# A change to a kernel

A Trainium2 kernel in raw Bass. Each change is traced through the code before it is run; then its result is given, and at the end why.

## The inputs

From the reference program:

~~~python
kernel_name = 'mk_vit_tower_d2_tok_img512_r4_47bc6d'
~~~

The reference program's inputs, by name, type and shape:

~~~text
x: float32 [128, 3, 176, 208]
L0_tok_W: float32 [128, 768]
L0_tok_b: float32 [128]
L0_tok_cls_token: float32 [1, 1, 128]
L0_tok_pos_emb: float32 [1, 144, 1]
L0_attn_ln_w: float32 [128]
L0_attn_ln_b: float32 [128]
L0_attn_in_proj_w: float32 [768, 128]
L0_attn_in_proj_b: float32 [768]
L0_attn_conv_w: float32 [256, 1, 4]
L0_attn_conv_b: float32 [256]
L0_attn_delta_w: float32 [256, 128]
L0_attn_delta_b: float32 [256]
L0_attn_state_mix: float32 [256]
L0_attn_skip_scale: float32 [256]
L0_attn_out_proj_w: float32 [128, 256]
L0_attn_out_proj_b: float32 [128]
L0_ffn_mr_w: float32 [3, 128, 128]
L0_ffn_mr_b: float32 [3, 128]
L0_ffn_mv_w: float32 [3, 128, 128]
L0_ffn_mv_b: float32 [3, 128]
L0_ffn_mv_alpha: float32 [3]
L0_ffn_gate_w: float32 [128, 8]
L0_ffn_gate_b: float32 [8]
L0_ffn_e_w1: float32 [8, 128, 512]
L0_ffn_e_b1: float32 [8, 512]
L0_ffn_e_w2: float32 [8, 512, 128]
L0_ffn_e_b2: float32 [8, 128]
L0_ffn_ln1_g: float32 [128]
L0_ffn_ln1_b: float32 [128]
L0_ffn_ln2_g: float32 [128]
L0_ffn_ln2_b: float32 [128]
L0_ffn_ln3_g: float32 [128]
L0_ffn_ln3_b: float32 [128]
L1_attn_w_qkv: float32 [128, 384]
L1_attn_b_qkv: float32 [384]
L1_attn_w_out: float32 [128, 128]
L1_attn_b_out: float32 [128]
L1_ffn_Wg: float32 [128, 16]
L1_ffn_bg: float32 [16]
L1_ffn_We: float32 [16, 128, 128]
L1_ffn_be: float32 [16, 128]
~~~

## The kernel

This version passes the check below. Parts that the changes do not touch are left out, as marked.

~~~python
from contextlib import ExitStack
import numpy as np
import concourse.bass as bass
from concourse import mybir
F32 = mybir.dt.float32
I32 = mybir.dt.int32
BF16 = mybir.dt.bfloat16
ALU = mybir.AluOpType
ACT = mybir.ActivationFunctionType
AX_X = mybir.AxisListType.X
D = 128
PATCH = 16
# ... lines 13 to 15 left out
NPATCH = GW * GH
S = NPATCH + 1
IMGS = 4
T = IMGS * S
T2 = T // 2
G = 96
NG = T // G
E = 8
FF = 512
FC = FF // 128
BLK = 256
BR = 4
CB = BLK // 128
HEADS = 8
HD = D // HEADS
QH = 4
WIN = 32
QB = 16
NQB = S // QB
KW = 128
STARTS = (0, S - KW)
NWIN = len(STARTS)
QK = 2 * WIN + QB
UB = 4
NU = IMGS * NQB // UB
# ... lines 41 to 65 left out
def const_rows(images):
# ... lines 67 to 75 left out
    where, at = {}, 0
# ... lines 77 to 80 left out
def const_tiles():
# ... lines 82 to 98 left out
    where, at = {}, 0
# ... lines 100 to 103 left out
def build(nc, images, a):
    tokens, REGION, NB = sizes(images)
    ITERS = images // (2 * IMGS)
# ... lines 107 to 110 left out
    with ExitStack() as ctx:
        def sem(name):
            return ctx.enter_context(nc.semaphore(name))
        def sems(name):
            return [sem(f"{name}{s}") for s in range(2)]
        def sb(name, shape, dt=F32, where=ctx):
            return where.enter_context(nc.sbuf_tensor(name, shape, dt))
# ... lines 118 to 121 left out
        P = [[ctx.enter_context(nc.psum_tensor(f"psum{s}{k}", [128, 2, 512], F32)) for k in range(2)]
# ... lines 123 to 125 left out
        def two(ap):
            return ap.rearrange("p (g n) -> p g n", g=2)
# ... lines 128 to 137 left out
        def C(name):
            o, n = cw[name]
            return cst[:, o:o + n]
# ... lines 141 to 143 left out
        def V(name, k=0):
            o, n = COLS[name]
            return col[:, o + k:o + k + 1]
        def RR(name):
            o, n = ROWS[name]
            return row[:, o:o + n]
        slots = sb("slots", [G, ITERS * 4 * NG])
        weights = sb("weights", [G, ITERS * 4 * NG])
        out_rows = sb("out_rows", [G, ITERS * 4 * NG])
        chosen = sb("chosen", [G, E])
# ... lines 154 to 163 stand in the diff
        prep_act = sem("prep_act")
        prep_pe = sem("prep_pe")
        consts_ready = sem("consts_ready")
        held = {"sync": sem("held_sync"), "pool": sem("held_pool"), "tensor": sem("held_tensor")}
        def first(n):
            return isinstance(n, int) and n == 0
        def hold(eng, s, value):
            eng.wait_ge(s, value)
            eng.sem_inc(held["pool" if eng is nc.gpsimd else "sync"], 1)
# ... lines 173 to 203 left out
        pooled, pooled_ready = sb("pooled", [128, T // 2], F32, mem_a), sem("pooled_ready")
# ... lines 205 to 235 left out
        A0, A1, B0, B1 = P[0][0], P[0][1], P[1][0], P[1][1]
        def both(bank):
            return bank[:, :, 0:T2]
# ... lines 239 to 251 left out
        class Item:
            def __init__(self, n, s):
                self.n, self.s = n, s
            def upto(self, per, k):
                return per * (2 * self.n + self.s) + k
            def old(self, k):
                return not isinstance(self.n, int) or 2 * self.n + self.s >= k
# ... lines 259 to 297 left out
        def a_prep_vector(v):
# ... lines 299 to 348 left out
            v.sem_inc(consts_ready, 1)
# ... lines 350 to 353 left out
            v.sem_inc(consts_ready, 1)
# ... lines 355 to 364 left out
            v.sem_inc(consts_ready, 1)
# ... lines 366 to 372 left out
            v.sem_inc(consts_ready, 1)
        def a_prep_scalar(act):
            act.wait_ge(loaded, 16 * NLOADS)
            o, _ = COLS["state_mix"]
            nc.scalar.activation(decay[:], col[:, o:o + 2], ACT.Tanh, scale=0.5).then_inc(prep_act, 1)
            act.wait_ge(consts_ready, 3)
            nc.scalar.activation(alpha[:], alpha[:], ACT.Exp).then_inc(prep_act, 1)
        def a_prep_tensor(pe):
# ... lines 381 to 384 left out
            for k in range(3):
                last = nc.tensor.matmul(P[0][0][:, 0, 9 + k:10 + k], w_mv[:, k, :], V("ln1_b"), start=True, stop=True)
            last.then_inc(prep_pe, 1)
            pe.wait_ge(consts_ready, 1)
            for r in range(3):
                last = nc.tensor.transpose(A0[:, 0, r * D:(r + 1) * D], w_mr[:, r, :], C("ident"))
            last.then_inc(prep_pe, 1)
# ... lines 392 to 395 left out
            nc.tensor.matmul(A1[:, 1, 0:1], C("center"), tiny[:, 5:6], start=True, stop=True).then_inc(prep_pe, 1)
        def a_tensor(pe):
            a_prep_tensor(pe)
            pe.wait_ge(consts_ready, 4)
            def project(bank, w, src):
                for g in range(2):
                    last = nc.tensor.matmul(bank[:, g, 0:T2], w, two(src)[:, g, :], start=True, stop=True)
                return last
            def embed(x, bank):
                for g in range(2):
                    for k in range(KC):
                        last = nc.tensor.matmul(bank[:, g, 0:2 * NPATCH], w_tok[:, k, :],
                                                xin[x.s][:, k, g * 2 * NPATCH:(g + 1) * 2 * NPATCH],
                                                start=(k == 0), stop=(k == KC - 1))
                    last.then_inc(tok_done, 1)
            def unit_in(x, u, bank):
                project(bank, w_in[:, u, :], xn2[x.s][:]).then_inc(unit_done, 1)
            def out_proj(y, bank):
                pe.wait_ge(gated, y.upto(2, 2))
                for g in range(2):
                    for c in range(2):
                        last = nc.tensor.matmul(bank[:, g, 0:T2], w_out[:, c, :], two(acc[y.s][c][:])[:, g, :],
                                                start=(c == 0), stop=(c == 1))
                last.then_inc(out_done, 1)
            def pool_proj(r, src, bank):
                for g in range(2):
# ... lines 422 to 426 left out
                    last = nc.tensor.matmul(dst, w_mr[:, r, :], part, start=(r < 2), stop=(r != 1))
                return last
            def turn(z, bank):
# ... lines 430 to 432 left out
                for g in range(NG):
                    last = nc.tensor.matmul(logit_bank(bank)[:, g * E:(g + 1) * E], x2[z.s][:, g * G:(g + 1) * G],
                                            w_gate[:], start=True, stop=True)
                last.then_inc(turned, 1)
# ... lines 437 to 441 left out
                nc.tensor.matmul(dst, C("before")[0:G, :], picks[z.s][:], start=True, stop=False)
# ... lines 443 to 448 left out
            def step(x, y, z, w):
# ... lines 450 to 467 left out
                if z:
                    if w:
                        pe.wait_ge(route_step, w.upto(ROUTE, 16))
                    project(A1, w_mv[:, 1, :], x1[:]).then_inc(mv_done, 1)
                if x:
# ... lines 473 to 475 left out
                    project(A0, C("center"), h0[x.s][:]).then_inc(centered0, 1)
                if z:
                    project(B0, w_mv[:, 2, :], x1[:]).then_inc(mv_done, 1)
                if x:
# ... lines 480 to 482 left out
                    project(B1, C("mean"), sq[:]).then_inc(variance0, 1)
# ... lines 484 to 487 left out
                if z:
                    pe.wait_ge(mixed, z.upto(3, 3))
                    project(A1, C("center"), pre[:]).then_inc(centered3, 1)
                if y:
# ... lines 492 to 494 left out
                    project(B1, C("center"), h1[y.s][:]).then_inc(centered1, 1)
                if z:
                    pe.wait_ge(squared3, z.upto(1, 1))
                    project(B0, C("mean"), sqf[:]).then_inc(variance3, 1)
# ... lines 499 to 503 left out
                if y:
# ... lines 505 to 507 left out
                    project(A0, C("mean"), sqf[:]).then_inc(variance1, 1)
# ... lines 509 to 551 left out
        def a_scalar(act):
            a_prep_scalar(act)
            act.wait_ge(consts_ready, 4)
            def unit_out(x, u, bank):
                act.wait_ge(unit_done, x.upto(8, u + 1))
                half = u not in DRIVE
                nc.scalar.activation(two(unit[x.s][u][:]), both(bank), ACT.Tanh,
                                     bias=(in_half if half else in_bias)[:, u:u + 1], scale=0.5 if half else 1.0
                                     ).then_inc(unit_act, 1)
            def unit_proj(x, u, bank):
                act.wait_ge(unit_done, x.upto(8, u + 1))
                nc.scalar.activation(two(zproj[x.s][PROJ.index(u)][:]), both(bank), ACT.Identity,
                                     bias=in_bias[:, u:u + 1])
# ... lines 565 to 660 left out
        def a_vector(v):
# ... lines 662 to 696 left out
            def step(x, y, z, w):
# ... lines 698 to 728 left out
                if x:
                    v.wait_ge(rstd0, x.upto(2, 1))
                    v.tensor_tensor(two(xn2[x.s][:]), both(A0), two(rb[:]), ALU.mult).then_inc(normed, 1)
                    v.wait_ge(rstd0, x.upto(2, 2))
                    v.tensor_tensor(two(xn1[x.s][:]), both(A0), two(ra[:]), ALU.mult).then_inc(normed, 1)
# ... lines 734 to 742 left out
                if y:
                    v.wait_ge(rstd1, y.upto(1, 1))
                    v.tensor_tensor(two(x0[:]), both(B1), two(rf[:]), ALU.mult).then_inc(pool_step, 1)
                    v.wait_ge(pool_step, y.upto(3, 1))
                    p2 = x0[:].rearrange("p (n k) -> p n k", k=2)
                    v.tensor_reduce(pool2[:], p2, AX_X, ALU.add).then_inc(pool_step, 1)
# ... lines 749 to 799 left out
        def route_first(v, z, bank):
# ... lines 801 to 806 left out
            v.tensor_reduce(top1[s][:], logit[s][:], AX_X, ALU.max).then_inc(route_step, 1)
            route_after(v, z, 2)
            v.tensor_tensor(cand[s][:], logit[s][:], over_e(top1[s][:]), ALU.is_equal).then_inc(route_step, 1)
        def route_best(v, z, src, pick, k):
# ... lines 811 to 815 left out
            v.tensor_reduce(best[s][:], cand[s][:], AX_X, ALU.max).then_inc(route_step, 1)
            route_after(v, z, k + 2)
            v.tensor_tensor(pick[s][:], cand[s][:], over_e(best[s][:]), ALU.is_equal).then_inc(route_step, 1)
        def route_mask(v, z):
# ... lines 820 to 824 left out
            v.tensor_reduce(top2[s][:], lmask[s][:], AX_X, ALU.max).then_inc(route_step, 1)
# ... lines 826 to 858 left out
        def route_weights(v, z):
            s = z.s
            def at(choice):
                return weights[:, bass.DynSlice(z.n * 4 * NG + s * 2 * NG + choice * NG, NG)]
            v.wait_ge(wexp_done, z.upto(2, 2))
            v.reciprocal(at(0), wsum[s][:]).then_inc(route_step, 1)
            route_after(v, z, 22)
            v.tensor_tensor(at(1), wexp[s][:], at(0), ALU.mult).then_inc(route_step, 1)
# ... lines 867 to 920 left out
        loaded_c, c_ready, bias_done = sem("loaded_c"), sem("c_ready"), sem("bias_done")
# ... lines 922 to 925 left out
        TB = [P[s][0][:, 0, 0:BLK] for s in range(2)]
        YB = [P[s][0][:, 0, BLK:2 * BLK] for s in range(2)]
# ... lines 928 to 937 left out
        def b_sync(sp):
# ... lines 939 to 941 left out
            for e in range(E + 1):
                if e < E:
                    n = sp.value_load(tails[0:1, e:e + 1], min_val=0, max_val=tokens)
                    at = bass.DynSlice(n + e * REGION, BLK)
                else:
                    at = slice(E * REGION, E * REGION + BLK)
# ... lines 948 to 953 left out
            def load(b):
# ... lines 955 to 963 left out
                sp.dma_start(w_blk[b.q][:], a["w_exp"][bass.DynSlice(e * 128, 128), :]).then_inc(w_landed[b.q], 16)
# ... lines 965 to 978 left out
        def b_tensor(pe):
# ... lines 980 to 982 left out
            nc.tensor.matmul(YB[0][:, 0:E], C("ones")[0:G, :], chosen[:], start=True, stop=True).then_inc(count_done, 1)
            def turn_in(b):
# ... lines 985 to 987 left out
                for c in range(CB):
                    last = nc.tensor.transpose(TB[b.s][:, c * 128:(c + 1) * 128], rows_in[b.q][:, c, :], C("ident"))
                last.then_inc(in_turned[b.s], 1)
# ... lines 991 to 998 left out
            def outputs(b):
                for t in range(CB):
                    for c in range(FC):
                        if t == 0:
                            pe.wait_ge(hid_ready[b.s], FC * b.k + c + 1)
                        last = nc.tensor.matmul(YB[b.s][:, t * 128:(t + 1) * 128],
# ... lines 1005 to 1007 left out
                last.then_inc(y_done[b.s], 1)
# ... lines 1009 to 1015 left out
            nc.tensor.matmul(TB[1][:, 0:1], w_att[:], V("v_b"), start=True, stop=True).then_inc(bias_done, 1)
            pe.wait_ge(table_ready, 1)
            pe.wait_ge(c_ready, 1)
# ... lines 1019 to 1026 left out
        def b_scalar(act):
            act.preload_act_table(ACT.Gelu_apprx_tanh)
            def block(b):
                for c in range(FC):
# ... lines 1031 to 1033 left out
                    nc.scalar.activation(hid[b.s][:, c, :], HB[b.s][c % HK], ACT.Gelu_apprx_tanh,
                                         bias=w_blk[b.q][:, FF + FC * D + c:FF + FC * D + c + 1]
# ... lines 1036 to 1041 left out
        def b_vector(v):
            n = [0]
            def chain(ins):
                n[0] += 1
                ins.then_inc(table_step, 1)
                v.wait_ge(table_step, n[0])
# ... lines 1048 to 1055 left out
            chain(v.tensor_tensor_scan(ends[:], ones_e[:], nblk[:], 0.0, ALU.mult, ALU.add))
            blk = R("blk")[0:1, :]
            chain(v.tensor_tensor(past[:], blk.unsqueeze(2).to_broadcast([1, NB, E]),
                                  ends[0:1, :].unsqueeze(1).to_broadcast([1, NB, E]), ALU.is_ge))
            chain(v.tensor_reduce(blk_e[:], past[:], AX_X, ALU.add))
            chain(v.tensor_tensor(past[:], past[:], nblk[0:1, :].unsqueeze(1).to_broadcast([1, NB, E]), ALU.mult))
            chain(v.tensor_reduce(blk_done[:], past[:], AX_X, ALU.add))
            chain(v.tensor_tensor(blk_done[:], blk, blk_done[:], ALU.subtract))
            chain(v.tensor_scalar(blk_done[:], blk_done[:], float(BLK), None, ALU.mult))
            chain(v.scalar_tensor_tensor(out=blk_done[:], in0=blk_e[:], scalar=float(REGION), in1=blk_done[:],
                                         op0=ALU.mult, op1=ALU.add))
            chain(v.tensor_scalar(table[:, 0:NB], blk_done[:], float(E * REGION), None, ALU.min))
            v.tensor_scalar(table[:, NB:2 * NB], blk_e[:], float(E - 1), None, ALU.min).then_inc(table_ready, 1)
            v.wait_ge(bias_done, 1)
            v.tensor_tensor(att_bias[:], TB[1][:, 0:1], V("attn_b"), ALU.add).then_inc(c_ready, 1)
# ... lines 1071 to 1081 stand in the diff
            chain(v.tensor_tensor(over[:, 1:E, 0], shift[:, 1:E], shift[:, 0:E - 1], ALU.subtract))
            chain(v.tensor_scalar(out_rows[:], slots[:], shift[0:G, 0:1], None, ALU.add))
            for e in range(1, E):
                chain(v.tensor_scalar(moved[:], slots[:], float(e * REGION), over[0:G, e:e + 1, 0], ALU.is_ge, ALU.mult))
                chain(v.tensor_tensor(out_rows[:], out_rows[:], moved[:], ALU.add))
            v.sem_inc(out_rows_step, 1)
# ... lines 1088 to 1109 left out
        PH = 2 * HD
        NT = D // PH
        NI = IMGS
        RING = 3
        def pair_c(name, shape, dt=F32):
            return pair(name, shape, dt, mem_c)
        def one_c(name, shape, dt=F32):
            return sb(name, shape, dt, mem_c)
        def ring_c(name, shape, dt=F32):
            return [sb(f"{name}{k}", shape, dt, mem_c) for k in range(RING)]
        h1c, x2c = pair_c("h1c", [128, T]), pair_c("x2c", [128, T])
        ycho, ysum = pair_c("ycho", [G, 2 * NG, D]), one_c("ysum", [G, NG, D])
        prec, x3 = one_c("prec", [128, T]), one_c("x3", [128, T])
# ... lines 1123 to 1131 stand in the diff
        att = one_c("att", [128, T])
        means = one_c("means", [128, NI])
        l16, c16, p16 = (one_c(name, [NI, E2]) for name in ("l16", "c16", "p16"))
        m16, b16, g16, gdiag = one_c("m16", [NI, 1]), one_c("b16", [NI, 1]), one_c("g16", [NI, 1]), one_c("gdiag", [NI, NI])
        pick_i, gate_bc = one_c("pick_i", [NI, 1], I32), one_c("gate_bc", [128, NI])
        wsel, outs = one_c("wsel", [128, IMGS, D + 1]), pair_c("outs", [128, T])
        h_landed, gathered = sems("h_landed"), sems("gathered")
        place_ready, ysum_step, moe_done, prec_ready = sem("place_ready"), sem("ysum_step"), sem("moe_done"), sem("prec_ready")
# ... lines 1140 to 1146 stand in the diff
        norm5_pe, norm5_act, xm_ready, means_ready = sem("norm5_pe"), sem("norm5_act"), sem("xm_ready"), sem("means_ready")
        router_done, pick_step, pick_exp, gate_done = sem("router_done"), sem("pick_step"), sem("pick_exp"), sem("gate_done")
        gate_ready, wsel_landed, last_done = sem("gate_ready"), sem("wsel_landed"), sem("last_done")
        out_step, out_stored = sem("out_step"), sems("out_stored")
        zeroed = sem("zeroed")
        HEAD = 3
        PICK = 9
# ... lines 1154 to 1159 stand in the diff
            return lambda ap: ap.rearrange("p (b k q) -> p b k q", k=QK // QB, q=QB)[:, c, lo:hi:step, :]
        def pv_bank():
            return VB[:, 0:UB * PH].rearrange("p (b j q) -> p b j q", b=UB, j=2)
        def sum_bank():
            return VB[:, UB * PH:UB * PH + UB * QB].rearrange("p (b q) -> p b q", b=UB)
        def blocks(u):
            return [((u * UB + b) // NQB, (u * UB + b) % NQB) for b in range(UB)]
        def key_range(qb):
            return slice(first_key(qb), first_key(qb) + QK)
        def in_window(qb):
            at = first_key(qb) - STARTS[window(qb)]
            return slice(at, at + QK)
        def at_edge(u):
            near = [b for b, (m, qb) in enumerate(blocks(u)) if qb * QB < WIN or S - (qb + 1) * QB < WIN]
# ... lines 1174 to 1176 left out
        class Single:
            def __init__(self, t):
                self.t = t
            def upto(self, per, k):
                return per * self.t + k
            def old(self, k):
                return not isinstance(self.t, int) or self.t >= k
# ... lines 1184 to 1204 left out
        def c_sync(sp):
# ... lines 1206 to 1219 left out
            def store(x):
                hold(sp, out_step, x.upto(IMGS + 1, IMGS + 1))
# ... lines 1222 to 1228 left out
                    store(z)
            c_steps(sp, step)
            for s in range(2):
                sp.wait_ge(out_stored[s], 16 * ITERS)
        def c_pool(pool):
# ... lines 1234 to 1278 stand in the diff
            for s in range(2):
                pe.wait_ge(rows_out_ready[s], NB // 2)
            def project(bank, w, src):
                for g in range(2):
                    last = nc.tensor.matmul(bank[:, g, 0:T2], w, two(src)[:, g, :], start=True, stop=True)
                return last
            def centre(bank, x, src):
                for g in range(2):
                    last = nc.tensor.matmul(bank[:, g, 0:T2], C("center"), src[:, x.half(g)], start=True, stop=True)
                return last
            def moe(x, bank):
                pe.wait_ge(ysum_step, x.upto(2, 2))
                for g in range(NG):
                    last = nc.tensor.transpose(bank[:, g // 3, (g % 3) * G:(g % 3 + 1) * G], ysum[:, g, :],
                                               C("ident")[0:G, 0:G])
                last.then_inc(moe_done, 1)
            def query_or_key(x, k, bank):
                for g in range(2):
                    last = nc.tensor.matmul(bank[:, g, 0:T2].rearrange("p (m n) -> p m n", m=2),
                                            w_qkv[:, k * D:(k + 1) * D], xq[:, 2 * g:2 * g + 2, :],
                                            start=True, stop=True)
                last.then_inc((q_done, k_done)[k], 1)
            def values_in(x, r, bank):
                for w in range(UB):
                    m, j = (r * UB + w) // NWIN, (r * UB + w) % NWIN
                    last = nc.tensor.matmul(bank[0:KW, 0, w * D:(w + 1) * D],
                                            xq[:, m, STARTS[j]:STARTS[j] + KW], w_qkv[:, 2 * D:3 * D],
                                            start=True, stop=True)
                last.then_inc(val_done, 1)
            def scores(x, u):
                if u >= 2 or (u == 0 and x.old(1)):
# ... lines 1310 to 1323 stand in the diff
                near = at_edge(u)
                if near:
                    mid = mask(near, 1, QK // QB - 1)
                    nc.tensor.matmul(mid(bank), ident_h[:], mid(part), start=False, stop=False)
                ends = mask(slice(0, UB), 0, QK // QB, QK // QB - 1)
                nc.tensor.matmul(ends(bank), ident_h[:], ends(part), start=False, stop=True).then_inc(scores_done, 1)
            def turn(x, u):
                if u or x.old(1):
                    pe.wait_ge(ext_ready, x.upto(NU, u))
                pe.wait_ge(ex_ready, x.upto(NU, u + 1))
                for b in range(UB):
                    done = nc.tensor.transpose(XB[0:KW, b * 128:(b + 1) * 128], ex[u][:, b, :], C("ident"))
                done.then_inc(ext_done, 1)
            def values(x, u):
                need = max(m * NWIN + window(qb) for m, qb in blocks(u)) // UB
                if u in (0, 4):
                    pe.wait_ge(val_ready, x.upto(NV, need + 1))
                if u or x.old(1):
                    pe.wait_ge(head_step, x.upto(HEAD * NU, HEAD * u))
                pe.wait_ge(ext_ready, x.upto(NU, u + 1))
                for j in range(2):
                    for t in range(NT):
                        at = slice(t * PH, (t + 1) * PH)
# ... lines 1347 to 1350 left out
                while b < UB:
# ... lines 1352 to 1355 left out
                    for t in range(NT):
                        at = slice(t * PH, (t + 1) * PH)
# ... lines 1358 to 1369 left out
            def last_layer(x, bank):
                pe.wait_ge(wsel_landed, x.upto(16 * IMGS, 16 * IMGS))
                for m in range(IMGS):
                    last = nc.tensor.matmul(bank[:, m // 2, (m % 2) * S:(m % 2 + 1) * S], wsel[:, m, 0:D],
                                            four(xm[:])[:, m, :], start=True, stop=True)
                last.then_inc(last_done, 1)
            def step(v, w, x, y, z):
                if x:
                    pe.wait_ge(xq_ready, x.upto(1, 1))
                    query_or_key(x, 0, A1)
# ... lines 1380 to 1385 left out
                if x:
                    pe.wait_ge(val_ready, x.upto(NV, 1))
                    query_or_key(x, 1, A0)
                if y:
                    turn(y, 8)
# ... lines 1391 to 1397 stand in the diff
                if x:
                    scores(x, 1)
                if z:
                    gates(z, A0)
                if x:
                    scores(x, 2)
                if y:
                    pe.wait_ge(att_ready, y.upto(NU, NU))
                    if x:
                        pe.wait_ge(val_ready, x.upto(NV, 2))
                    project(A1, w_att[:], att[:]).then_inc(proj_done, 1)
# ... lines 1409 to 1413 left out
                if y:
                    pe.wait_ge(h3_ready, y.upto(1, 1))
                    centre(A1, y, h3).then_inc(norm5_pe, 1)
# ... lines 1417 to 1419 left out
                if y:
                    if z:
                        pe.wait_ge(out_step, z.upto(IMGS + 1, IMGS))
                    pe.wait_ge(norm5_act, y.upto(3, 1))
                    project(A0, C("mean"), sq5[:]).then_inc(norm5_pe, 1)
# ... lines 1425 to 1429 left out
                if w:
                    if y:
                        pe.wait_ge(xm_ready, y.upto(1, 1))
                    elif x:
                        pe.wait_ge(val_ready, x.upto(NV, 2))
                    pe.wait_ge(prec_ready, w.upto(1, 1))
                    project(A1, C("center"), prec[:]).then_inc(norm3_pe, 1)
# ... lines 1437 to 1439 left out
                if w:
# ... lines 1441 to 1445 left out
                    project(A0, C("mean"), sq3[:]).then_inc(norm3_pe, 1)
# ... lines 1447 to 1457 left out
                if w:
                    pe.wait_ge(h2_ready, w.upto(1, 1))
                    centre(A1, w, h2).then_inc(norm4_pe, 1)
# ... lines 1461 to 1463 left out
                if w:
# ... lines 1465 to 1467 left out
                    project(A0, C("mean"), sq4[:]).then_inc(norm4_pe, 1)
# ... lines 1469 to 1480 left out
        def c_scalar(act):
            act.preload_act_table_set("natural_log_exp_and_others")
            act.wait_ge(c_ready, 2)
            act.wait_ge(zeroed, 1)
            def square(x, dst, bank, pe_done, done):
                act.wait_ge(pe_done, x.upto(2, 1))
                nc.scalar.activation(two(dst[:]), both(bank), ACT.Square).then_inc(done, 1)
            def inverse_root(x, dst, bank, pe_done, done):
                act.wait_ge(pe_done, x.upto(2, 2))
                nc.scalar.activation(two(dst[:]), both(bank), ACT.Ln, bias=eps_col[:, 0:1]).then_inc(done, 1)
                act.wait_ge(done, x.upto(3, 2))
# ... lines 1492 to 1499 stand in the diff
                    act.wait_ge(scores_done, x.upto(NU, 0))
                nc.scalar.activation(two_two(keys[:]), both(bank).rearrange("p g (m n) -> p g m n", m=2),
                                     ACT.Identity, bias=V("k_b")).then_inc(k_ready, 1)
            def value(x, r, bank):
                act.wait_ge(val_done, x.upto(NV, r + 1))
                if x.old(1):
                    act.wait_ge(pv_done, x.upto(NU, last_use(r) + 1 - NU))
                nc.scalar.activation(val[:, r * UB:(r + 1) * UB, :].rearrange("p w d -> p (w d)"),
                                     bank[0:KW, 0, :], ACT.Copy).then_inc(val_ready, 1)
            def exps(x, u):
                if x.old(1):
                    act.wait_ge(ext_done, x.upto(NU, u + 1 - NU))
                act.wait_ge(min_ready, x.upto(NU, u + 1))
# ... lines 1513 to 1516 left out
            def turned(x, u):
                if u >= RING or x.old(1):
                    act.wait_ge(pv_done, x.upto(NU, u + 1 - RING))
                act.wait_ge(ext_done, x.upto(NU, u + 1))
# ... lines 1521 to 1573 left out
        def c_vector(v):
            v.wait_ge(out_rows_step, 1)
            for s in range(2):
                v.wait_ge(block_stored[s], 16 * (NB // 2))
            for u in range(NU):
                last = v.memset(ex[u][:], 0.0)
            last.then_inc(zeroed, 1)
            def row_numbers(x):
                if x.old(2):
# ... lines 1583 to 1594 stand in the diff
                v.wait_ge(pv_done, x.upto(NU, u + 1))
                v.reciprocal(inv[:], sum_bank()).then_inc(head_step, 1)
                v.tensor_scalar(half[:], pv_bank()[:, :, 0, :], parity[:, 0:1], None, ALU.mult).then_inc(head_step, 1)
            def heads(x, u):
                v.wait_ge(head_step, x.upto(HEAD * NU, HEAD * u + 2))
                v.scalar_tensor_tensor(out=one_head[:], in0=pv_bank()[:, :, 1, :], scalar=parity[:, 1:2], in1=half[:],
                                       op0=ALU.mult, op1=ALU.add).then_inc(head_step, 1)
                v.wait_ge(head_step, x.upto(HEAD * NU, HEAD * u + 3))
                v.tensor_tensor(att[:, u * UB * QB:(u + 1) * UB * QB].rearrange("p (b q) -> p b q", b=UB),
                                one_head[:], inv[:], ALU.mult).then_inc(att_ready, 1)
            def residual(x):
                v.wait_ge(out_step, x.upto(IMGS + 1, IMGS))
                v.tensor_tensor(outs[x.s][:], outs[x.s][:], h3[:, x.s * T:(x.s + 1) * T], ALU.add).then_inc(out_step, 1)
            def last_layer(x, bank):
                v.wait_ge(gate_ready, x.upto(1, 1))
                v.wait_ge(last_done, x.upto(1, 1))
                if x.old(2):
                    v.wait_ge(out_stored[x.s], 16 * x.n)
                for m in range(IMGS):
# ... lines 1614 to 1616 left out
            def step(v_, w, x, y, z):
                if v_:
                    row_numbers(v_)
                if w:
                    v.wait_ge(moe_done, w.upto(1, 1))
                    v.wait_ge(h_landed[w.s], 32 * w.n + 32)
                    v.tensor_tensor(two(prec[:]), both(A0), two(x2c[w.s][:]), ALU.add).then_inc(prec_ready, 1)
                if y:
# ... lines 1625 to 1630 stand in the diff
                    heads(y, 7)
                if x:
                    minimum(x, 0)
                if z:
                    pick_gate(v, z)
# ... lines 1636 to 1643 left out
                if y:
                    v.wait_ge(proj_done, y.upto(1, 1))
                    v.scalar_tensor_tensor(out=two(h3[:, y.s * T:(y.s + 1) * T]), in0=both(A1), scalar=att_bias[:, 0:1],
                                           in1=two(h2[:, y.s * T:(y.s + 1) * T]), op0=ALU.add, op1=ALU.add).then_inc(h3_ready, 1)
# ... lines 1648 to 1655 left out
                if y:
                    v.wait_ge(norm5_act, y.upto(3, 3))
                    v.tensor_tensor(two(xm[:]), both(A1), two(r5[:]), ALU.mult).then_inc(xm_ready, 1)
# ... lines 1659 to 1664 left out
                if y:
                    v.wait_ge(xm_ready, y.upto(1, 1))
                    v.tensor_reduce(means[:], four(xm[:]), AX_X, ALU.add).then_inc(means_ready, 1)
                if x:
                    minimum(x, 5)
                if w:
                    v.wait_ge(norm3_act, w.upto(3, 3))
                    v.scalar_tensor_tensor(out=two(x3[:]), in0=both(A1), scalar=V("ln3_g"), in1=two(r3[:]),
# ... lines 1673 to 1675 left out
                if w:
                    v.wait_ge(x3_ready, w.upto(1, 1))
                    v.scalar_tensor_tensor(out=h2[:, w.s * T:(w.s + 1) * T], in0=x3[:], scalar=V("ln3_b"), in1=h1c[w.s][:],
                                           op0=ALU.add, op1=ALU.add).then_inc(h2_ready, 1)
                if x:
                    heads(x, 3)
# ... lines 1682 to 1689 stand in the diff
                    heads(x, 4)
                    minimum(x, 7)
                if w:
                    v.wait_ge(norm4_act, w.upto(3, 3))
                    if w.old(1):
                        v.wait_ge(val_done, w.upto(NV, 0))
                    v.tensor_tensor(two_two(xq[:]), both(A1).rearrange("p g (m n) -> p g m n", m=2),
                                    two(r4[:]).rearrange("p g (m n) -> p g m n", m=2), ALU.mult).then_inc(xq_ready, 1)
            c_steps(v, step)
        def pick_expert(v, x):
# ... lines 1700 to 1705 left out
            v.tensor_reduce(m16[:], l16[:], AX_X, ALU.max).then_inc(pick_step, 1)
# ... lines 1707 to 1710 left out
            v.tensor_reduce(b16[:], c16[:], AX_X, ALU.max).then_inc(pick_step, 1)
            settled(4)
            v.tensor_scalar(b16[:], b16[:], -1.0, float(E2), ALU.mult, ALU.add).then_inc(pick_step, 1)
            settled(5)
            v.tensor_copy(pick_i[:], b16[:]).then_inc(pick_step, 1)
            v.tensor_tensor(l16[:], l16[:], m16[:].to_broadcast([NI, E2]), ALU.subtract).then_inc(pick_step, 1)
        def pick_gate(v, x):
# ... lines 1718 to 1720 left out
            v.tensor_scalar(gdiag[:], C("ident")[0:NI, 0:NI], g16[:, 0:1], None, ALU.mult).then_inc(pick_step, 1)
# ... lines 1722 to 1801 left out
~~~

## The check

Each version is built for the chip and then run in the instruction-level simulator with its race detector on. The run must end, and the outputs must be finite and agree with the reference within bounds. A version can fail by a data race, a semaphore race, a deadlock, NaN or inf, wrong values, a read of memory that it has not written, or a refusal by the build. The simulator fills memory that was never written with NaN and refuses most reads of bytes that still belong to an earlier tile.

## Change 1, to the kernel above

~~~diff
--- before.py
+++ after.py
@@ -154,10 +154,10 @@
         table = sb("table", [1, 2 * NB], I32)
         tails = sb("tails", [1, E], I32)
         w_qkv, w_att, w_g = sb("w_qkv", [128, 3 * D]), sb("w_att", [128, D]), sb("w_g", [128, E2])
-        q_neg, att_bias = sb("q_neg", [128, 1]), sb("att_bias", [128, 1])
+        att_bias = sb("att_bias", [128, 1])
         band, ident_h = sb("band", [128, cw["band"][1]], BF16), sb("ident_h", [128, 128], BF16)
         parity, pair_ones = sb("parity", [128, 2]), sb("pair_ones", [KW, 2, 2 * HD])
-        quad = sb("quad", [128, QH])
+        quad, q_scale, q_bias = (sb(n, [128, QH]) for n in ("quad", "q_scale", "q_bias"))
         place = [sb(f"place{s}", [G, 2 * NG], I32) for s in range(2)]
         loaded = sem("loaded")
         prep = sem("prep")
@@ -1071,11 +1071,13 @@
             v.tensor_copy(band[:], C("band"))
             v.tensor_copy(ident_h[:], C("ident"))
             v.tensor_reduce(parity[:], C("head_rows").rearrange("p (t j) -> p j t", j=2), AX_X, ALU.add)
-            v.tensor_reduce(quad[:], C("head_rows").rearrange("p (t j) -> p j t", j=QH), AX_X, ALU.add)
+            chain(v.tensor_reduce(quad[:], C("head_rows").rearrange("p (t j) -> p j t", j=QH), AX_X, ALU.add))
+            chain(v.tensor_scalar(q_scale[:], quad[:], -float(HD) ** -0.5, None, ALU.mult))
+            chain(v.tensor_scalar(q_bias[:], q_scale[:], V("q_b"), None, ALU.mult))
             for j in range(2):
                 v.memset(pair_ones[:, j, j * HD:(j + 1) * HD], 1.0)
-                v.memset(pair_ones[:, j, (1 - j) * HD:(2 - j) * HD], 0.0)
-            v.tensor_scalar(q_neg[:], V("q_b"), -float(HD) ** -0.5, None, ALU.mult).then_inc(c_ready, 1)
+                last = v.memset(pair_ones[:, j, (1 - j) * HD:(2 - j) * HD], 0.0)
+            last.then_inc(c_ready, 1)
             chain(v.tensor_tensor(shift[:], ends[:], nblk[:], ALU.subtract))
             chain(v.tensor_scalar(shift[:], shift[:], float(BLK), None, ALU.mult))
             chain(v.tensor_tensor(shift[:], shift[:], R("first"), ALU.subtract))
@@ -1123,9 +1125,8 @@
         sq3, r3, sq4, r4, sq5, r5 = (one_c(name, [128, T]) for name in ("sq3", "r3", "sq4", "r4", "sq5", "r5"))
         h2, h3, xm = one_c("h2", [128, 2 * T]), one_c("h3", [128, 2 * T]), one_c("xm", [128, T])
         xq, keys = one_c("xq", [128, IMGS, S]), one_c("keys", [128, IMGS, S])
-        qs = pair_c("qs", [128, T])
         val = one_c("val", [KW, IMGS * NWIN, D])
-        qdiag = ring_c("qdiag", [128, UB, QH, QB])
+        qdiag = one_c("qdiag", [128, IMGS * NQB, QH, QB])
         ex = [one_c(f"ex{u}", [128, UB, KW]) for u in range(NU)]
         smin, ex_t = ring_c("smin", [128, UB]), ring_c("ex_t", [KW, UB, 128])
         inv, half, one_head = (one_c(name, [128, UB, QB]) for name in ("inv", "half", "one_head"))
@@ -1140,7 +1141,7 @@
         norm3_pe, norm3_act, x3_ready, h2_ready = sem("norm3_pe"), sem("norm3_act"), sem("x3_ready"), sem("h2_ready")
         norm4_pe, norm4_act, xq_ready = sem("norm4_pe"), sem("norm4_act"), sem("xq_ready")
         q_done, k_done, q_ready, k_ready = sem("q_done"), sem("k_done"), sem("q_ready"), sem("k_ready")
-        val_done, val_ready, qdiag_ready = sem("val_done"), sem("val_ready"), sem("qdiag_ready")
+        val_done, val_ready = sem("val_done"), sem("val_ready")
         scores_done, min_ready, ex_ready = sem("scores_done"), sem("min_ready"), sem("ex_ready")
         ext_done, ext_ready, pv_done = sem("ext_done"), sem("ext_ready"), sem("pv_done")
         head_step, att_ready, proj_done, h3_ready = sem("head_step"), sem("att_ready"), sem("proj_done"), sem("h3_ready")
@@ -1154,6 +1155,10 @@
         C_LAG = 4
         C_LEAD = 6
         S0, S1, XB, VB = P[1][0][:, 0, :], P[1][0][:, 1, :], P[1][1][:, 0, :], P[1][1][:, 1, :]
+        def stripe(j):
+            return qdiag[:, :, j, :].rearrange("p (g n) q -> p g n q", g=2)
+        def by_block(bank):
+            return both(bank).rearrange("p g (n q) -> p g n q", q=QB)
         def score_bank(u):
             return (S0, S1)[u % 2][:, 0:UB * QK]
         def mask(c, lo, hi, step=1):
@@ -1234,45 +1239,18 @@
             for s in range(2):
                 pool.wait_ge(block_stored[s], 16 * (NB // 2))
             pool.wait_ge(c_ready, 2)
-            def gather(x, ks):
-                if ks[0] == 0:
-                    hold(pool, place_ready, x.upto(1, 1))
-                    if x.old(2):
-                        hold(pool, moe_done, x.upto(1, -1))
-                for k in ks:
+            def gather(x):
+                hold(pool, place_ready, x.upto(1, 1))
+                if x.old(2):
+                    hold(pool, ysum_step, x.upto(2, -2))
+                for k in range(2 * NG):
                     pool.indirect_dma_start(
                         out=ycho[x.s][:, k, :], out_offset=None, in_=expert_out[:, :],
                         in_offset=bass.IndirectOffsetOnAxis(ap=place[x.s][:, k:k + 1], axis=0)
                     ).then_inc(gathered[x.s], 16)
-            def weighted_sum(x):
-                pool.wait_ge(gathered[x.s], 16 * 2 * NG * (x.n + 1))
-                w = weights[:, bass.DynSlice(x.n * 4 * NG + x.s * 2 * NG, 2 * NG)]
-                pool.tensor_tensor(ycho[x.s][:], ycho[x.s][:], w.unsqueeze(2).to_broadcast([G, 2 * NG, D]), ALU.mult
-                                   ).then_inc(ysum_step, 1)
-                pool.wait_ge(ysum_step, x.upto(2, 1))
-                if x.old(1):
-                    pool.wait_ge(moe_done, x.upto(1, 0))
-                pool.tensor_tensor(ysum[:], ycho[x.s][:, 0:NG, :], ycho[x.s][:, NG:, :], ALU.add
-                                   ).then_inc(ysum_step, 1)
-            def diagonal(x, u):
-                if u == 0:
-                    pool.wait_ge(q_ready, x.upto(1, 1))
-                if u >= RING or x.old(1):
-                    pool.wait_ge(scores_done, x.upto(NU, u + 1 - RING))
-                pool.tensor_tensor(
-                    qdiag[u % RING][:],
-                    qs[x.s][:, u * UB * QB:(u + 1) * UB * QB].rearrange("p (b q) -> p b q", b=UB).unsqueeze(2)
-                    .to_broadcast([128, UB, QH, QB]),
-                    quad[:].unsqueeze(1).unsqueeze(3).to_broadcast([128, UB, QH, QB]),
-                    ALU.mult).then_inc(qdiag_ready, 1)
             def step(v, w, x, y, z):
-                for u in range(NU):
-                    if x:
-                        diagonal(x, u)
-                    if v and u:
-                        gather(v, range(3 * (u - 1) // 2, 3 * u // 2))
                 if v:
-                    weighted_sum(v)
+                    gather(v)
             c_steps(pool, step)
         def c_tensor(pe):
             pe.wait_ge(c_ready, 2)
@@ -1310,14 +1288,15 @@
                     pe.wait_ge(ex_ready, x.upto(NU, u - 1 if u else 0))
                 if u == 0:
                     pe.wait_ge(k_ready, x.upto(1, 1))
-                pe.wait_ge(qdiag_ready, x.upto(NU, u + 1))
-                pe.sem_inc(held["tensor"], 1)
+                    pe.wait_ge(q_ready, x.upto(QH, QH))
+                if u != 1:
+                    pe.sem_inc(held["tensor"], 1)
                 bank = score_bank(u)
                 for b, (m, qb) in enumerate(blocks(u)):
                     for t in range(HEADS // QH):
                         at = slice(t * QH * HD, (t + 1) * QH * HD)
                         nc.tensor.matmul(bank[at, b * QK:(b + 1) * QK],
-                                         qdiag[u % RING][at, b, :, :].rearrange("p j q -> p (j q)"),
+                                         qdiag[at, u * UB + b, :, :].rearrange("p j q -> p (j q)"),
                                          keys[at, m, key_range(qb)], start=(b == 0), stop=False)
                 b0 = (u * UB) % NQB
                 part = band[:, b0 * QK:(b0 + UB) * QK]
@@ -1391,7 +1370,6 @@
                     values(y, 7)
                 if x:
                     scores(x, 0)
-                    pe.wait_ge(q_ready, x.upto(1, 1))
                     values_in(x, 1, A1)
                 if y:
                     values(y, 8)
@@ -1492,8 +1470,11 @@
                 nc.scalar.activation(dst[:], dst[:], ACT.Exp, scale=-0.5).then_inc(done, 1)
             def query(x, bank):
                 act.wait_ge(q_done, x.upto(1, 1))
-                nc.scalar.activation(two(qs[x.s][:]), both(bank), ACT.Identity, bias=q_neg[:, 0:1],
-                                     scale=-float(HD) ** -0.5).then_inc(q_ready, 1)
+                if x.old(1):
+                    act.wait_ge(scores_done, x.upto(NU, 0))
+                for j in range(QH // 2):
+                    nc.scalar.activation(stripe(j), by_block(bank), ACT.Identity, bias=q_bias[:, j:j + 1],
+                                         scale=q_scale[:, j:j + 1]).then_inc(q_ready, 1)
             def key(x, bank):
                 act.wait_ge(k_done, x.upto(1, 1))
                 if x.old(1):
@@ -1583,12 +1564,36 @@
                     v.wait_ge(gathered[x.s], 16 * 2 * NG * x.n)
                 v.tensor_copy(place[x.s][:], out_rows[:, bass.DynSlice(x.n * 4 * NG + x.s * 2 * NG, 2 * NG)]
                               ).then_inc(place_ready, 1)
+            def queries(x, bank):
+                v.wait_ge(q_done, x.upto(1, 1))
+                if x.old(1):
+                    v.wait_ge(scores_done, x.upto(NU, 0))
+                for j in range(QH // 2, QH):
+                    v.tensor_scalar(stripe(j), by_block(bank), q_scale[:, j:j + 1], q_bias[:, j:j + 1], ALU.mult, ALU.add
+                                    ).then_inc(q_ready, 1)
             def minimum(x, u):
                 if u >= RING or x.old(1):
                     v.wait_ge(ex_ready, x.upto(NU, u + 1 - RING))
                 v.wait_ge(scores_done, x.upto(NU, u + 1))
                 v.tensor_reduce(smin[u % RING][:], score_bank(u).rearrange("p (b k) -> p b k", b=UB), AX_X, ALU.min
                                 ).then_inc(min_ready, 1)
+            def weight(x, choice, k):
+                at = choice * NG + k
+                return weights[:, bass.DynSlice(x.n * 4 * NG + x.s * 2 * NG + at, 1)]
+            def first_choice(x):
+                v.wait_ge(gathered[x.s], 16 * 2 * NG * (x.n + 1))
+                for k in range(NG):
+                    last = v.tensor_scalar(ycho[x.s][:, k, :], ycho[x.s][:, k, :], weight(x, 0, k), None, ALU.mult)
+                last.then_inc(ysum_step, 1)
+            def second_choice(x):
+                v.wait_ge(ysum_step, x.upto(2, 1))
+                if x.old(1):
+                    v.wait_ge(moe_done, x.upto(1, 0))
+                for k in range(NG):
+                    last = v.scalar_tensor_tensor(out=ysum[:, k, :], in0=ycho[x.s][:, NG + k, :],
+                                                  scalar=weight(x, 1, k), in1=ycho[x.s][:, k, :],
+                                                  op0=ALU.mult, op1=ALU.add)
+                last.then_inc(ysum_step, 1)
             def halves(x, u):
                 if u or x.old(1):
                     v.wait_ge(att_ready, x.upto(NU, u))
@@ -1625,6 +1630,9 @@
                     halves(y, 5)
                     heads(y, 5)
                     minimum(y, 8)
+                if x:
+                    queries(x, A1)
+                if y:
                     halves(y, 6)
                     heads(y, 6)
                     halves(y, 7)
@@ -1682,8 +1690,12 @@
                     minimum(x, 6)
                 if y:
                     pick_expert(v, y)
+                if v_:
+                    first_choice(v_)
                 if x:
                     halves(x, 4)
+                if v_:
+                    second_choice(v_)
                 if z:
                     residual(z)
                 if x:
~~~

### Trace

1. The hunks in order.
- Declarations: `q_neg` goes; `q_scale`, `q_bias` come, [128, 4] each.
- `b_vector`: three chained ops build `quad`, `q_scale`, `q_bias`; `c_ready`'s second increment moves to the last memset.
- C buffers: `qs` goes; `qdiag` becomes one [128, 36, 4, 16] tile. Semaphore `qdiag_ready` goes.
- Helpers `stripe` and `by_block`.
- Pool: `weighted_sum` and `diagonal` go; `gather` is whole and holds on `ysum_step`.
- Tensor: `scores` waits `q_ready` at 4 per tile, and its `held` increment is skipped at u = 1; the wait before `values_in` goes.
- Scalar: `query` writes stripes 0 and 1 from A1.
- Vector: `queries` writes stripes 2 and 3 from A1; `first_choice` and `second_choice` replace the Pool sum.

2. Are the constants ready for their readers? Each op inside `chain(...)` is followed by a wait on `table_step`, so `quad` precedes `q_scale`, which precedes `q_bias`. The memset that increments `c_ready` to 2 is issued after those waits, and `c_scalar` begins with `act.wait_ge(c_ready, 2)`. The `parity` reduction was issued earlier on the same queue, and later chained completions stand between it and its use. This closes.

3. Are the values equal? Old: quad · (−s·q − s·q_b). New: q · (−s·quad) + (−s·quad·q_b). They are equal, and the signs agree with `ALU.min` and the unchanged bands.

4. Shapes. UB = 4 and NU = 9 (the printed `turn(y, 8)` is the last), so there are 36 query blocks, T = 576, T2 = 288. `stripe(j)` is [128, 2, 18, 16]; `by_block(A1)` is [128, 2, 18, 16] with a group step of 512. The bank holds column g·288 + m·144 + n, so block g·18 + n is u·UB + b. `scores` reads `qdiag[at, u * UB + b, :, :]`: u = 0 takes blocks 0 to 3, u = 4 takes 16 to 19, u = 8 takes 32 to 35. `blocks(u)` names the same images and blocks. Each stationary slice is a contiguous [64, 64].

5. Space: the new `qdiag` takes 36·64·4 = 9216 bytes. `qs` gave back 4608 and the ring 3072. Growth is about 1.5 KiB, and the total cannot be formed from the printed lines.

6. Can a query stripe overwrite one still being read? `query` and `queries` both wait `scores_done, x.upto(NU, 0)`, which is 9 for tile 1 and so on: all of the previous tile's score groups. The increment sits on the last matmul of a group, and matmuls complete in program order. Every old read is finished.

7. Does `q_ready` allow a partial count? Two increments come from Scalar and two from Vector. Tile 0 waits for 4, tile 1 for 8. Tile 1's increments need `q_done` 2, issued by Tensor after tile 0's scores, which waited for 4. All four are therefore required each time. The removed wait before `values_in(x, 1, A1)` is covered by the one in `scores(x, 0)`, just ahead on the same queue.

8. `held` at u = 1: that call has no wait, because `u >= 2` and `u == 0` are both false. Its bank was freed by the u = 0 wait on `ex_ready`, which covers the whole previous tile.

9. Can the new order close a cycle? Vector's `queries(x, A1)` follows `minimum(y, 8)`, so its `scores_done` wait is already met. Tensor issues `query_or_key(x, 0, A1)` at the step's head, ahead of `values(y, 7)`, which needs `heads(y, 6)` after `queries`. Scalar's place for `query` lies in left-out lines. No cycle appears in what is printed.

10. Pool removal. The old hold on `moe_done` becomes `ysum_step, x.upto(2, -2)`. For tile 2 this is 2: both increments of tile 0, the previous user of `ycho[0]`. For tile 3 it is 4. `first_choice` waits the full `16 * 2 * NG * (x.n + 1)`, so no partial landing counts. `second_choice` waits `ysum_step` at 2t + 1 and `moe_done` at t before overwriting `ysum`. `place` is still guarded by the `gathered` wait in `row_numbers`.

11. Is `weight(x, choice, k)` legal as a scalar? It is a [96, 1] fp32 operand, a legal pointer-scalar shape, at a register-dependent offset. The Trainium skill does not say whether a pointer scalar may take its address from a register. `route_weights` shows register offsets only for tensor operands. The column order, choice·6 + k, matches the old broadcast. This remains an uncertainty, not a finding.

12. Who reads A1 after `q_done`? Scalar: `act.wait_ge(q_done, x.upto(1, 1))`, then two activations on `by_block(bank)`. Vector: `v.wait_ge(q_done, x.upto(1, 1))`, then two `tensor_scalar` ops on `by_block(A1)`. Both cover all 128 partitions and both banks of A1.
Does any semaphore order one engine after the other? The only other printed wait in either, on `scores_done`, is the same for both. `q_ready` is incremented by both but awaited only by Tensor. For tile 0 even the `scores_done` wait is absent. Nothing orders the two streams.

13. Are two reads harmless? The Trainium skill's PSUM page says two engines on one bank and quadrant at once raise `PSUM_COLLISION`, and that a ScalarE read against a VectorE read is included, with colliding readers mostly getting wrong data. The stripes written differ, but the bank read is the same. Elsewhere in the printed lines readers take turns: `minimum` reads a score bank and `exps` waits `min_ready`; the norm squares on Scalar precede the Vector product through `norm5_act`. The old `query` was the only reader of the query projection in A1.

14. Weighing. Layout, counts, slot reuse and the moved expert sum close. The register-addressed scalar is open but lacks evidence of refusal. The strongest fault is the unordered pair of reads of A1 in `query` and `queries`, present from the first tile. The forecast is a PSUM bank conflict reported as a data race; the main doubt is whether the detector counts two reads.

Verdict before the run: it fails with a data race (chance of passing: 45 in 100).

### Result

The version failed with a data race.

~~~text
PsumBankConflict: PSUM bank conflict (core 0): Activation READ(psum01) and the earlier DVE READ(psum01) both use PSUM bank 2, partitions 0-31, and nothing orders them: the earlier instruction is DVE instruction #2258 and engine Activation is only synchronized with DVE instructions through #2254.
Prior Instruction I-6549 : DVE TensorScalarPtr out=[dt.float32@qdiag_set+48:[[2304, 128], [64, 36], [1, 16]]] in=[dt.float32@psum01_set:[[1024, 128], [512, 2], [1, 288]], dt.float32@q_scale_set+3:[[4, 128], [1, 1]], dt.float32@q_bias_set+3:[[4, 128], [1, 1]]] op0=AluOpType.mult reverse0=False op1=AluOpType.add reverse1=False apply_transpose=False is_tensor_scalar_addr=False is_scalar_tensor_tensor=False is_tensor_tensor_scan=False negate_second_output=False  update:S[q_ready]++1
Current Instruction I-3517 : ACT Activation wait:S[q_done]>=1 out=[dt.float32@qdiag_set:[[2304, 128], [64, 36], [1, 16]]] in=[dt.float32@psum01_set:[[1024, 128], [512, 2], [1, 288]], dt.float32@q_bias_set:[[4, 128], [1, 1]], dt.float32@q_scale_set:[[4, 128], [1, 1]], 0] func=ActivationFunctionType.Identity  update:S[q_ready]++1
~~~

## Trying a fix

Step 12 found this fault. The DVE read of `psum01` is stripe 3 in `queries` (`q_scale_set+3`, #2258). The Activation read, stripe 0 in `query`, knows DVE only through #2254. The repair must order both A1 readers; Vector can await Scalar's two `q_ready` increments.

~~~diff
--- before.py
+++ after.py
@@ -1569,4 +1569,5 @@
                 if x.old(1):
                     v.wait_ge(scores_done, x.upto(NU, 0))
+                v.wait_ge(q_ready, x.upto(QH, QH // 2))
                 for j in range(QH // 2, QH):
                     v.tensor_scalar(stripe(j), by_block(bank), q_scale[:, j:j + 1], q_bias[:, j:j + 1], ALU.mult, ALU.add
~~~

Vector now reads A1 only after both Scalar activations, at a count of 4t + 2 that its own later increments cannot supply. Tensor still requires 4t + 4. The new risk is a cycle through `query`'s place in left-out lines; the printed Tensor order puts later work behind `scores(x, 0)`, so Scalar likely does not need Vector's later heads first. A hidden fault in the expert sum on Vector remains possible. Chance of passing: 84 in 100.

The patched version passed the check.

The run confirms that the added wait closes the conflict and causes no deadlock there; it was not run on a chip. The patch cures the fault: Vector reads A1 only after both Scalar activations. It gives up the overlap of the two engines' stripes and keeps the rest of the change. The `q_done` and `scores_done` waits in `queries` are now implied. The place of Scalar's `query` was a guess at left-out lines.

## Why change 1 failed

The rule that decides the case is in the Trainium skill's PSUM page: two engines on one bank and quadrant conflict, reads against reads included. Disjoint columns of `qdiag` on the output side do not matter. Before the change Scalar's `query` alone drained the projection, so no order between two readers was needed. By that page, overlapping reads on a trn2 chip raise `PSUM_COLLISION` and mostly return wrong data; not run.

The trace in hindsight. The forecast was right. Steps 12 and 13 decided it, and the result settles step 14's doubt whether the detector counts two reads: it does.

Recounted: 36 blocks, T2 = 288, 9216 bytes for `qdiag` against 4608 + 3072 returned, `q_ready` at 4 then 8, `scores_done` at 9 for tile 1, `ysum_step` at 2 for tile 2. All hold. In the patched version Vector's own wait on `q_ready` stands at 2 for tile 0 and 6 for tile 1. Its increments come after that wait, so Scalar's two have to complete the count.

Step 9 rested partly on left-out lines; the passing run shows no cycle, with the added wait included. Step 11's open doubt, the pointer scalar at a register-held offset, is settled for the build and the simulator: the patched version keeps `weight(x, choice, k)` and passed. Nothing was run on a chip.

To carry over. When work that drains one PSUM bank is split between ScalarE and VectorE, check that a semaphore orders the two engines' accesses to each bank and quadrant that both touch, reads against reads included; disjoint outputs and a shared wait on the producing matmul do not.
